# Causal latent attention with top-two mixture-of-experts and layer norm

A Trainium2 kernel in raw Bass, and a series of changes to it. Each change is traced through the code, then its result is given.

The kernel works in phases: `weight_phase` folds weights, `attention_phase` runs the attention units through four `ring` banks, three score banks and `o_ps`, `routing_phase` assigns tokens to slots, `expert_phase` runs the expert layers on the slots, and `combine_phase` merges the results. Each phase gives every engine that it uses its own instruction queue, and explicit semaphores order the engines against each other and against buffer reuse. In `attention_phase` one list of items, ordered by `PLACES`, drives all queues, and each item that uses `ring` has a number in `ring_place`. `combine_phase` treats 64 tiles as 16 groups of `CG` = 4: the sync engine loads `x1` into three buffers, GpSimd gathers two expert rows per token into `y` and adds a bias into `xb`, the vector engine mixes and takes moments, and the scalar engine computes roots and writes the normalized output.

## The inputs

The reference program's inputs, by name, type and shape:

~~~text
L0_attn_x: float32 [8, 1024, 256]
L0_attn_c_attn_w: float32 [768, 256]
L0_attn_c_attn_b: float32 [768]
L0_attn_q2l_w: float32 [32, 16]
L0_attn_q2l_b: float32 [32]
L0_attn_kv2l_w: float32 [32, 16]
L0_attn_kv2l_b: float32 [32]
L0_attn_l2o_w: float32 [16, 32]
L0_attn_l2o_b: float32 [16]
L0_attn_wqk_w: float32 [32, 32]
L0_attn_wqk_b: float32 [32]
L0_attn_cproj_w: float32 [256, 256]
L0_attn_cproj_b: float32 [256]
L0_ffn_gate_w: float32 [256, 8]
L0_ffn_w1: float32 [8, 256, 512]
L0_ffn_b1: float32 [8, 512]
L0_ffn_ln1_g: float32 [8, 512]
L0_ffn_ln1_b: float32 [8, 512]
L0_ffn_w2: float32 [8, 512, 256]
L0_ffn_b2: float32 [8, 256]
L0_ffn_ln_g: float32 [256]
L0_ffn_ln_b: float32 [256]
~~~

## The kernel

This version passes the check below. Parts that the changes do not touch are left out, as marked.

~~~python
from contextlib import ExitStack
import numpy as np
import concourse.bass as bass
from concourse import mybir
F32, F32R, BF16 = mybir.dt.float32, mybir.dt.float32r, mybir.dt.bfloat16
I32, U32 = mybir.dt.int32, mybir.dt.uint32
ACT = mybir.ActivationFunctionType
ALU = mybir.AluOpType
AX_X = mybir.AxisListType.X
P = 128
B, T, C = 8, 1024, 256
NH, HD, L = 16, 16, 32
HG = P // L
GROUPS = NH // HG
KC = C // P
TB = T // P
HALF = 512
E, H = 8, 512
FC = H // P
TILES = B * TB
MAX_TILES = 2 * TILES + E
HALF_TILES = MAX_TILES // 2
CG = 4
BF16_BITS = ("mask", "before", "ones")
EPS = 1e-5
NEG = -1e30
STEPS = [(0, (0, 1)), (0, (2, 3)), (1, (0, 1)), (1, (2, 3)), (1, (4, 5)), (1, (6, 7))]
DIAG_STEPS = (0, 1, 4, 5)
UNITS = GROUPS * B
VW = HD + 1
def weight_phase(nc, dram, wts, consts, lat_dram):
    with ExitStack() as ctx:
        sb = lambda name, shape, dt=F32: ctx.enter_context(nc.sbuf_tensor(name, shape, dt))
        sem = lambda name: ctx.enter_context(nc.semaphore(name))
# ... lines 35 to 50 left out
        lat_ps = [ctx.enter_context(nc.psum_tensor(f"lat_ps{i}", [P, HALF], F32)) for i in range(4)]
        vo_ps = [ctx.enter_context(nc.psum_tensor(f"vo_ps{i}", [P, HALF], F32)) for i in range(2)]
        m_ps = ctx.enter_context(nc.psum_tensor("m_ps", [P, HALF], F32))
        b_ps = ctx.enter_context(nc.psum_tensor("b_ps", [P, HALF], F32))
# ... lines 55 to 64 left out
        def _(sp):
            for dst, name in loads:
                sp.dma_start(dst[:], dram[name]).then_inc(loaded, 16)
            sp.wait_ge(split, 1)
            for g in range(GROUPS):
                for i, src in enumerate((lat_hi, lat_lo)):
                    sp.dma_start(lat_dram[g, :, :, :, i, :],
                                 src[:, :, :, P * g:P * g + P].bitcast(F32)).then_inc(lat_kept, 16)
            sp.wait_ge(lat_kept, 16 * 2 * GROUPS)
        @block.tensor
        def _(pe):
            pe.wait_ge(loaded, 16 * len(loads))
            for i in range(2):
                last = nc.tensor.matmul(m_ps[:, 0:P], kv_bd[:, i, :], lo_bd[:, i, :], start=i == 0, stop=i == 1)
            last.then_inc(m_done, 1)
            for kc in range(KC):
                for side in range(2):
                    for i in range(2):
                        nc.tensor.matmul(lat_ps[2 * kc + side][:, 2 * P * i:2 * P * i + 2 * P],
                                         wn[:, 2 * side + i, P * kc:P * kc + P], bd_lat[:, side, :],
                                         start=True, stop=True)
            for side in range(2):
                for g in range(GROUPS):
                    nc.tensor.matmul(b_ps[:, GROUPS * side + g:GROUPS * side + g + 1],
                                     bd_lat[:, side, P * (g % 2):P * (g % 2) + P],
                                     b_cols[:, 2 * side + g // 2:2 * side + g // 2 + 1], start=True, stop=True)
            pe.wait_ge(m_copied, 1)
            for kc in range(KC):
                for i in range(2):
                    nc.tensor.matmul(vo_ps[kc][:, P * i:P * i + P], wn[:, 4 + i, P * kc:P * kc + P], vo_m[:],
                                     start=True, stop=True)
            for i in range(2):
                cols = slice(2 * P + P * i, 2 * P + P * i + P)
                nc.tensor.matmul(b_ps[:, cols], vo_m[:], bv_rep[:, i, :], start=True, stop=False)
                nc.tensor.matmul(b_ps[:, cols], lo_bd[:, 0, :], kvb_rep[:, 0, :], start=False, stop=False)
                last = nc.tensor.matmul(b_ps[:, cols], lo_bd[:, 1, :], kvb_rep[:, 1, :], start=False, stop=True)
            last.then_inc(folded, 1)
            pe.wait_ge(vo_b_ready, 1)
            for i in range(2):
                last = nc.tensor.matmul(m_ps[:, 0:C], vo_b[:, i, :], wts["cproj"][:, i, :], start=i == 0, stop=i == 1)
            last.then_inc(zb_done, 1)
        @block.vector
        def _(dve):
            dve.wait_ge(m_done, 1)
            nc.vector.tensor_copy(vo_m[:], m_ps[:, 0:P]).then_inc(m_copied, 1)
            nc.vector.tensor_scalar(wts["wqk"][:], wqk_raw[:], L ** -0.5, None, ALU.mult)
            nc.vector.tensor_scalar(wts["q_bias"][:], qb_raw[:], L ** -0.5, None, ALU.mult)
            dve.wait_ge(folded, 1)
            nc.vector.tensor_scalar(vo_b[:].rearrange("p i c -> p (i c)"), b_ps[:, 2 * P:4 * P], lo_b[:, 0:1], None,
                                    ALU.add).then_inc(vo_b_ready, 1)
            for kc in range(KC):
                for side in range(2):
                    nc.vector.tensor_copy(lat_hi[:, kc, side, :], lat_ps[2 * kc + side][:]).then_inc(hi_ready, 1)
                nc.vector.tensor_copy(wts["vo_hi"][:, kc, :], vo_ps[kc][:, 0:C]).then_inc(hi_ready, 1)
            dve.wait_ge(hi_ready, 3 * KC)
            for kc in range(KC):
                for side in range(2):
                    nc.vector.tensor_tensor(lat_lo[:, kc, side, :], lat_ps[2 * kc + side][:],
                                            lat_hi[:, kc, side, :].bitcast(F32), ALU.subtract)
                nc.vector.tensor_tensor(wts["vo_lo"][:, kc, :], vo_ps[kc][:, 0:C],
                                        wts["vo_hi"][:, kc, :].bitcast(F32), ALU.subtract)
            for side in range(2):
                nc.vector.tensor_scalar(wts["lat_bias"][:, side, :], b_ps[:, GROUPS * side:GROUPS * side + GROUPS],
                                        lat_b[:, side:side + 1], None, ALU.add)
            dve.wait_ge(zb_done, 1)
            nc.vector.tensor_tensor(wts["z_bias"][:], m_ps[:, 0:C], cproj_b[:], ALU.add).then_inc(split, 1)
            dve.wait_ge(split, 1)
PLACES = {
    "LAT": (-51, 0), "Uq": (-50.5, 0.875), "SWAPq": (-47.5, 0), "ROPEq": (-45, 0), "WQ": (-41.5, 1.75),
    "QL": (-41.25, 1.625), "STACKq": (-35, 1.125), "Uk": (-42.75, 0.875), "SWAPk": (-42.25, 0), "ROPEk": (-36, 0.75),
    "KH": (-34, 1.5), "KL": (-33, 1.375), "STACKk": (-29.25, 7), "S": (-28, 22.375), "MT": (-6, 0), "MD": (-0.5, 0),
    "PV": (5, 2), "OE": (11.5, 15.875), "PACK": (26.25, 0), "RCP": (29.75, 0), "INV": (31.5, 0), "Y": (36.25, 0),
    "X": (-60, 1.75), "V": (-22.5, 0.875), "RES": (2, 0), "ZB": (11.5, 0), "C": (37.25, 1), "NORM": (48.25, 0),
    "NX": (52, 0.625), "ZT": (53, 1.125), "G": (55, 1.125), "STORE": (66.25, 0)}
def attention_phase(nc, dram, wts, consts, lat_dram, inv_dram, x1_dram, logits_dram):
    with ExitStack() as ctx:
        sb = lambda name, shape, dt=F32: ctx.enter_context(nc.sbuf_tensor(name, shape, dt))
        sem = lambda name: ctx.enter_context(nc.semaphore(name))
        lat_w = sb("lat_w", [P, KC, 2, 2, P], F32R)
        x_raw = sb("x_raw", [P, T])
        x_hi = sb("x_hi", [P, KC, T], F32R)
        x_lo = sb("x_lo", [P, KC, T], F32R)
        u = [sb(f"u{s}", [P, T]) for s in range(2)]
        u_rot = [sb(f"u_rot{s}", [P, T]) for s in range(2)]
        hi = u_rot
        q_stack = [sb("q_stack_a", [3 * L + 2, 2, HG, HALF], F32R), sb("q_stack_b", [3 * L + 2, 3, HG, HALF], F32R)]
# ... lines 151 to 170 left out
        ring = [ctx.enter_context(nc.psum_tensor(f"ring{i}", [P, HALF], F32)) for i in range(4)]
        sc = [ctx.enter_context(nc.psum_tensor(f"scores_T{i}", [P, HALF], F32)) for i in range(3)]
        o_ps = ctx.enter_context(nc.psum_tensor("o_ps", [P, HALF], F32))
# ... lines 174 to 207 left out
            def put(name, *items):
                first, pace = PLACES[name]
                at.extend((first + pace * i, it) for i, it in enumerate(items))
# ... lines 211 to 244 left out
        RING = ("S", "U", "WQ", "MT", "C", "ZT", "G", "V")
        ring_place = {it: i for i, it in enumerate(it for it in items if it[0] in RING)}
        def freed(it):
            kind = it[0]
            if kind == "S":
                return max_taken, 48 * it[1] + s_place[it[2:]] + 1
            if kind == "U":
                return u_ready[it[2]], 2 * it[1] + it[3] + 1
            if kind == "WQ":
                return q_lo_ready, 2 * it[1] + it[2] + 1
            if kind == "MT":
                return max_lo_ready, it[1] + 1
            if kind == "V":
                return v_ready, TB // 2 * it[1] + it[2] + 1
            signal = {"C": z_ready, "ZT": z_T_ready, "G": logits_ready}[kind]
            return signal, TB * it[1] + it[2] + 1
# ... lines 261 to 263 left out
        def _(sp):
            for it in items:
# ... lines 266 to 280 left out
                elif kind == "STACK":
# ... lines 282 to 288 left out
                    for i, src in enumerate(((hi[0], hi[0], u[0]), (hi[1], u[1], hi[1]))[side]):
                        sp.dma_start(dst[L * i:L * i + L].bitcast(F32), src[:, cols]).then_inc(stacked[side][part], 16)
                elif kind == "MD":
                    for i, (src, signal) in enumerate(((max_hi, max_hi_ready), (max_lo, max_lo_ready))):
                        sp.wait_ge(signal, n + 1)
                        for part in range(2):
                            sp.dma_start(q_stack[part][3 * L + i:3 * L + i + 1, row_buf(n, part)].bitcast(F32),
# ... lines 296 to 321 left out
                    sp.wait_ge(x1_ready, TB * n + TB)
                    sp.dma_start(x1_dram[n].rearrange("(tb p) c -> p tb c", p=P), z[:]).then_inc(x1_stored, 16)
                    sp.wait_ge(logits_ready, TB * n + TB)
                    sp.dma_start(logits_dram[n].rearrange("tb p e -> p tb e"), logits[:]).then_inc(logits_stored, 16)
            sp.wait_ge(x1_stored, 16 * B)
            sp.wait_ge(logits_stored, 16 * B)
        @block.tensor
        def _(pe):
            for it in items:
                kind, n = it[:2]
                if kind in RING:
                    place = ring_place[it]
                    out = ring[place % 4]
                    if place >= 4:
                        pe.wait_ge(*freed(ring_users[place - 4]))
                if kind == "B":
                    s, h = it[2:]
                    t = 2 * (24 * n + HG * s + h)
                    if s == 0 and h == 0:
                        pe.wait_ge(max_row, 64 * n + 64)
                        if n == 0:
                            pe.wait_ge(consts_set, 3)
                    c, blocks = step_blocks(s)
                    for j, (kb, q0, w, cols) in enumerate(blocks):
                        if t + j >= 3:
                            pe.wait_ge(exp_done, t + j - 2)
                        nc.tensor.matmul(sc[(t + j) % 3][:, HALF - w:HALF], k_stack[:, n % 2, h, P * kb:P * kb + P],
                                         q_stack[c][:, row_buf(n, c), h, q0 - HALF * c:q0 - HALF * c + w],
                                         start=True, stop=True).then_inc(sc_full, 1)
                elif kind == "PV":
                    s, j = it[2:]
# ... lines 353 to 363 left out
                    for h in range(HG):
                        last = nc.tensor.matmul(o_ps[32 * h:32 * h + VW, q0 - HALF * c:HALF],
                                                v_ones[:, b % 2, kb, HG * g + h, :], probs[:, s % 2, h, cols],
                                                start=kb == 0, stop=kb == 4 * c + 3)
                    last.then_inc(pv_done, 1)
                elif kind == "V":
                    if it[2] == 0:
                        pe.wait_ge(x_lo_ready, KC * (n + 1))
                    for j in range(2):
# ... lines 373 to 375 left out
                        for i, (a, w_, kc) in enumerate(terms):
                            last = nc.tensor.matmul(out[:, C * j:C * j + C], a[:, kc, t], w_[:, kc, :],
                                                    start=i == 0, stop=i == 5)
                    last.then_inc(ring_full, 1)
                elif kind == "U":
                    side, part = it[2:]
# ... lines 382 to 386 left out
                    for i, (w_, a, kc) in enumerate(terms):
                        last = nc.tensor.matmul(out[:], lat_w[:, kc, side, w_, :], a[:, kc, cols],
                                                start=i == 0, stop=i == 5)
                    last.then_inc(ring_full, 1)
                elif kind == "WQ":
                    part = it[2]
                    pe.wait_ge(rope_done[0], 2 * n + part + 1)
                    nc.tensor.matmul(out[:], wts["wqk"][:], u[0][:, HALF * part:HALF * part + HALF],
                                     start=True, stop=True).then_inc(ring_full, 1)
                elif kind == "S":
                    h, qb, part = it[2:]
# ... lines 398 to 405 left out
                    nc.tensor.matmul(out[:, 0:k1 - k0], q_stack[qb // 4][0:3 * L, row_buf(n, qb // 4), h, P * (qb % 4):P * (qb % 4) + P],
                                     k_stack[0:3 * L, n % 2, h, k0:k1], start=True, stop=True).then_inc(ring_full, 1)
                elif kind == "MT":
                    pe.wait_ge(max_taken, 48 * n + 48)
                    nc.tensor.transpose(out[0:HG * TB, 0:P], neg_max[:, n % 2, :],
                                        consts["ident"][:]).then_inc(ring_full, 1)
                elif kind == "C":
                    tb = it[2]
                    if tb == 0:
                        pe.wait_ge(y_ready, 2 * n + 2)
                    for i in range(2):
                        last = nc.tensor.matmul(out[:, 0:C], y_T[:, i, P * tb:P * tb + P], wts["cproj"][:, i, :],
                                                start=i == 0, stop=i == 1)
                    last.then_inc(ring_full, 1)
                elif kind == "ZT":
                    tb = it[2]
                    pe.wait_ge(x1_ready, TB * n + tb + 1)
                    for kc in range(KC):
                        last = nc.tensor.transpose(out[:, P * kc:P * kc + P], z[:, tb, P * kc:P * kc + P],
                                                   consts["ident"][:])
                    last.then_inc(ring_full, 1)
                elif kind == "G":
                    tb = it[2]
                    pe.wait_ge(z_T_ready, TB * n + tb + 1)
                    for kc in range(KC):
                        last = nc.tensor.matmul(out[:, 0:E], z_T[:, tb % 2, P * kc:P * kc + P],
                                                wts["gate"][:, kc, :], start=kc == 0, stop=kc == KC - 1)
                    last.then_inc(ring_full, 1)
        @block.scalar
        def _(act):
            for it in items:
# ... lines 437 to 449 left out
                elif kind == "U":
                    side, part = it[2:]
                    act.wait_ge(ring_full, place + 1)
                    if part == 0 and n:
                        for signal in stacked[side]:
                            act.wait_ge(signal, 48 * n)
                    nc.scalar.activation(u[side][:, HALF * part:HALF * part + HALF], src[:], ACT.Identity,
                                         bias=wts["lat_bias"][:, side, n % GROUPS:n % GROUPS + 1]
                                         ).then_inc(u_ready[side], 1)
                elif kind == "WQ":
                    cols = slice(HALF * it[2], HALF * it[2] + HALF)
                    act.wait_ge(ring_full, place + 1)
                    nc.scalar.activation(hi[0][:, cols].bitcast(F32R), src[:], ACT.Identity,
                                         bias=wts["q_bias"][:, 0:1]).then_inc(q_hi_ready, 1)
                elif kind == "KH":
                    cols = slice(HALF * it[2], HALF * it[2] + HALF)
                    act.wait_ge(rope_done[1], 2 * n + it[2] + 1)
                    nc.scalar.activation(hi[1][:, cols].bitcast(F32R), u[1][:, cols],
                                         ACT.Identity).then_inc(k_hi_ready, 1)
                elif kind == "MT":
                    act.wait_ge(ring_full, place + 1)
                    if n:
                        act.wait_ge(max_row, 64 * n)
                    nc.scalar.activation(max_hi[:], src[0:HG * TB, 0:P], ACT.Identity).then_inc(max_hi_ready, 1)
                elif kind == "OE":
                    c = it[2]
# ... lines 476 to 623 left out
def routing_phase(nc, dram, logits_dram, experts, routes, token_of_slot):
    with ExitStack() as ctx:
        sb = lambda name, shape, dt=F32: ctx.enter_context(nc.sbuf_tensor(name, shape, dt))
        sem = lambda name: ctx.enter_context(nc.semaphore(name))
# ... lines 628 to 652 left out
        within_ps = ctx.enter_context(nc.psum_tensor("within_ps", [P, HALF], F32))
        count_ps = ctx.enter_context(nc.psum_tensor("count_ps", [P, HALF], F32))
        tok_ps = ctx.enter_context(nc.psum_tensor("tok_ps", [P, HALF], F32))
# ... lines 656 to 671 left out
        def _(sp):
            for dst, name in table_loads:
                sp.dma_start(dst[:], dram[name]).then_inc(tables, 16)
            sp.dma_start(logits[:], logits_dram.rearrange("b t p e -> p (b t) e")).then_inc(logits_loaded, 16)
            sp.dma_start(b_raw[:], dram["b12"]).then_inc(b_loaded, 16)
            for name in ("ln1_g", "ln1_b"):
                sp.dma_start(experts[name][:], dram[name]).then_inc(ln1_loaded, 16)
            sp.wait_ge(zero_set, 1)
            sp.dma_start(token_of_slot.rearrange("(p s) o -> p (s o)", p=P), zero_ids[:]).then_inc(zeroed, 16)
            for i, (w, e) in enumerate(parts):
                if i >= 2:
                    sp.wait_ge(w_lo_ready, i - 1)
                sp.dma_start(w_raw[i % 2][:], dram[w][:, e, :]).then_inc(w_loaded[i % 2], 16)
            sp.wait_ge(scattered, 16 * 2 * TILES)
            sp.dma_start(tok_rows[:], token_of_slot.rearrange("(a s p) o -> s a (p o)", a=2, p=P)).then_inc(
                tok_loaded, 16)
            sp.wait_ge(b_zeroed, 1)
            sp.wait_ge(b_split, 1)
            for i, part in enumerate((b_hi, b_lo)):
                sp.dma_start(experts["b"][i:i + 1].bitcast(F32), part[:].bitcast(F32)).then_inc(b_kept, 16)
            sp.wait_ge(b_kept, 32)
            sp.wait_ge(ln1_loaded, 32)
        @block.tensor
        def _(pe):
            pe.wait_ge(tables, 16 * len(table_loads))
            pe.wait_ge(pos_ready, 1)
            flat = chosen[:].rearrange("p t e -> p (t e)")
            nc.tensor.matmul(within_ps[:], before[:], flat, start=True, stop=True)
            nc.tensor.matmul(count_ps[:], ones[:], flat, start=True, stop=True).then_inc(counted, 1)
            pe.wait_ge(tok_f_ready, 1)
            for a in range(2):
                last = nc.tensor.transpose(tok_ps[:, HALF_TILES * a:HALF_TILES * (a + 1)], tok_f[:, a, :],
                                           routes["ident"][0:HALF_TILES, 0:HALF_TILES])
            last.then_inc(tok_turned, 1)
        @block.scalar
        def _(act):
            act.wait_ge(diff_ready, 1)
            nc.scalar.activation(tmp1[:], tmp1[:], ACT.Exp).then_inc(exp_ready, 1)
            for i, (w, e) in enumerate(parts):
                act.wait_ge(w_loaded[i % 2], 16 * (i // 2 + 1))
                nc.scalar.activation(of_expert(experts[w + "_hi"], e), w_raw[i % 2][:],
                                     ACT.Identity).then_inc(w_hi_ready, 1)
        @block.gpsimd
        def _(pool):
            nc.gpsimd.memset(zero_ids[:], 0).then_inc(zero_set, 1)
            pool.wait_ge(zeroed, 16)
            pool.wait_ge(tables, 16 * len(table_loads))
            pool.wait_ge(pos_ready, 2)
            for k in range(2):
                for j in range(TILES):
                    nc.gpsimd.indirect_dma_start(
                        token_of_slot, bass.IndirectOffsetOnAxis(routes["slot"][:, k, j:j + 1], 0),
                        ids[:, j:j + 1], None).then_inc(scattered, 16)
# ... lines 725 to 727 left out
            def then(ins):
                steps[0] += 1
                ins.then_inc(step, 1)
                dve.wait_ge(step, steps[0])
            def over_tiles(a):
                return a[:].unsqueeze(2).to_broadcast(full)
# ... lines 734 to 805 left out
def expert_phase(nc, experts, routes, x1_rows, y_rows):
    with ExitStack() as ctx:
        sb = lambda name, shape, dt=F32: ctx.enter_context(nc.sbuf_tensor(name, shape, dt))
        sem = lambda name: ctx.enter_context(nc.semaphore(name))
# ... lines 810 to 821 left out
        ps = lambda name: [ctx.enter_context(nc.psum_tensor(f"{name}{a}", [P, HALF], F32)) for a in range(2)]
# ... lines 823 to 835 left out
        def _(pool):
            pool.wait_ge(half_set, 1)
            for k in range(-5, MAX_TILES):
                if tile(k + 5):
                    j = k + 5
                    if j >= 4:
                        pool.wait_ge(xt_full, j - 3)
                    nc.gpsimd.indirect_dma_start(
                        x_in[j % 4][:], None, x1_rows,
                        bass.IndirectOffsetOnAxis(routes["token"][:, j // HALF_TILES, j % HALF_TILES:j % HALF_TILES + 1], 0)
                    ).then_inc(x_in_loaded[j % 4], 16)
                if tile(k + 1):
                    j = k + 1
                    pool.wait_ge(ve_done, j + 1)
                    nc.gpsimd.tensor_tensor(h_rstd[j % 2][:], h_ve[j % 2][:], routes["minus_half"][:],
                                            ALU.pow).then_inc(rstd_done, 1)
        @block.sync
        def _(sp):
            for k in range(MAX_TILES):
                sp.wait_ge(y_ready, k + 1)
                sp.dma_start(y_rows[P * k:P * k + P, :], y_out[k % 2][:]).then_inc(y_stored[k % 2], 16)
            for a in range(2):
                sp.wait_ge(y_stored[a], 16 * HALF_TILES)
        @block.tensor
        def _(pe):
            def expert(j):
                return pe.value_load(routes["expert"][0:1, j:j + 1], min_val=0, max_val=E - 1)
            for k in range(-3, MAX_TILES + 1):
                if tile(k):
# ... lines 865 to 867 left out
                    for f in range(FC):
                        last = nc.tensor.transpose(ht_ps[k % 2][:, P * f:P * f + P], h_norm[k % 2][:, P * f:P * f + P],
                                                   routes["ident"][:])
                    last.then_inc(ht_full, 1)
                if tile(k - 1):
                    j = k - 1
# ... lines 874 to 883 left out
                    nc.tensor.matmul(y_ps[j % 2][:, 0:C], routes["ones2"][:], experts["b"][:, bass.ds(e, 1), H:H + C],
                                     start=False, stop=True).then_inc(y_full, 1)
                if tile(k + 3):
                    j = k + 3
# ... lines 888 to 890 left out
                    for kc in range(KC):
                        last = nc.tensor.transpose(xt_ps[j % 2][:, P * kc:P * kc + P], x_in[j % 4][:, P * kc:P * kc + P],
                                                   routes["ident"][:])
                    last.then_inc(xt_full, 1)
                if tile(k + 2):
                    j = k + 2
# ... lines 897 to 904 left out
                    nc.tensor.matmul(h_ps[j % 2][:], routes["ones2"][:], experts["b"][:, bass.ds(e, 1), 0:H],
                                     start=False, stop=True).then_inc(h_full, 1)
        @block.scalar
        def _(act):
            for k in range(-3, MAX_TILES + 1):
                if tile(k):
                    e = act.value_load(routes["expert"][0:1, k:k + 1], min_val=0, max_val=E - 1)
                    act.wait_ge(ht_full, k + 1)
                    if k >= 2:
                        act.wait_ge(g_lo_ready, 2 * (k - 1))
                        act.wait_ge(y_full, k - 1)
                    for i, part in enumerate(pairs):
                        for f in range(part.start, part.stop):
                            nc.scalar.activation(g[k % 2][:, f, :], ht_ps[k % 2][:, P * f:P * f + P], ACT.Gelu,
                                                 bias=experts["ln1_b"][:, f, bass.ds(e, 1)],
                                                 scale=experts["ln1_g"][:, f, bass.ds(e, 1)]).then_inc(g_done, 1)
                        act.wait_ge(g_done, FC * k + part.stop)
                        nc.scalar.activation(g_hi[k % 2][:, part, :], g[k % 2][:, part, :],
                                             ACT.Identity).then_inc(g_hi_ready, 1)
                if tile(k - 1):
                    j = k - 1
                    act.wait_ge(y_full, j + 1)
                    if j >= 2:
                        act.wait_ge(y_stored[j % 2], 16 * (j // 2))
                    nc.scalar.activation(y_out[j % 2][:], y_ps[j % 2][:, 0:C], ACT.Identity).then_inc(y_ready, 1)
                if tile(k + 3):
                    j = k + 3
                    act.wait_ge(xt_full, j + 1)
                    if j >= 2:
                        act.wait_ge(h_full, j - 1)
                    nc.scalar.activation(x_hi[j % 2][:].rearrange("p k t -> p (k t)"), xt_ps[j % 2][:, 0:C],
                                         ACT.Identity).then_inc(xe_hi_ready, 1)
        @block.vector
        def _(dve):
            nc.vector.memset(routes["minus_half"][:], -0.5).then_inc(half_set, 1)
            def split_g(k, i):
                part = pairs[i]
                dve.wait_ge(g_hi_ready, 2 * k + i + 1)
                nc.vector.tensor_tensor(g_lo[k % 2][:, part, :], g[k % 2][:, part, :],
                                        g_hi[k % 2][:, part, :].bitcast(F32), ALU.subtract).then_inc(g_lo_ready, 1)
            for k in range(-3, MAX_TILES + 1):
                if tile(k + 2):
                    j = k + 2
                    dve.wait_ge(xe_hi_ready, j + 1)
                    nc.vector.tensor_tensor(x_lo[j % 2][:].rearrange("p k t -> p (k t)"), xt_ps[j % 2][:, 0:C],
                                            x_hi[j % 2][:].rearrange("p k t -> p (k t)").bitcast(F32),
                                            ALU.subtract).then_inc(xe_lo_ready, 1)
                if tile(k + 1):
                    j = k + 1
                    dve.wait_ge(h_full, j + 1)
                    nc.vector.bn_stats(h_stats[j % 2][:], h_ps[j % 2][:]).then_inc(stats_done, 1)
                    dve.wait_ge(stats_done, j + 1)
                    nc.vector.bn_aggr(h_mv[j % 2][:], h_stats[j % 2][:]).then_inc(mv_done, 1)
                    dve.wait_ge(mv_done, j + 1)
                    nc.vector.tensor_scalar(h_ve[j % 2][:], h_mv[j % 2][:, 1:2], EPS, None, ALU.add).then_inc(ve_done, 1)
                if tile(k):
                    split_g(k, 0)
                if tile(k + 1):
                    j = k + 1
                    dve.wait_ge(rstd_done, j + 1)
                    if j >= 2:
                        dve.wait_ge(ht_full, j - 1)
                    nc.vector.tensor_scalar(h_norm[j % 2][:], h_ps[j % 2][:], h_mv[j % 2][:, 0:1], h_rstd[j % 2][:, 0:1],
                                            ALU.subtract, ALU.mult).then_inc(h_norm_ready, 1)
                if tile(k):
                    split_g(k, 1)
def combine_phase(nc, dram, routes, x1_dram, y_rows, out):
    with ExitStack() as ctx:
        sb = lambda name, shape, dt=F32: ctx.enter_context(nc.sbuf_tensor(name, shape, dt))
        sem = lambda name: ctx.enter_context(nc.semaphore(name))
        n_groups = TILES // CG
        y = [[sb(f"y{k}_{a}", [P, CG, C]) for a in range(3)] for k in range(2)]
        x1 = [sb(f"x1_{a}", [P, CG, C]) for a in range(3)]
        xb = [sb(f"xb_{a}", [P, CG, C]) for a in range(2)]
        f = [sb(f"f_{a}", [P, CG, C]) for a in range(2)]
        v = [sb(f"v_{a}", [P, CG, C]) for a in range(2)]
        o = [sb(f"o_{a}", [P, CG, C]) for a in range(2)]
        g_rep, b_rep = sb("ln_g_rep", [P, C]), sb("ln_b_rep", [P, C])
        stats = sb("c_stats", [P, 2, CG, 6])
        mv = sb("c_mv", [P, 2, 2, CG, 2])
        ve = sb("c_ve", [P, 2, CG])
        sd = sb("c_sd", [P, 2, CG])
        guess, err = sb("c_guess", [P, 2, CG]), sb("c_err", [P, 2, CG])
        rstd = sb("c_rstd", [P, 2, 2, CG])
        nmr = sb("c_nmr", [P, 2, CG])
        gb_loaded = sem("gb_loaded")
        x1_loaded = [sem(f"x1_loaded{a}") for a in range(3)]
        y_loaded = [sem(f"y_loaded{a}") for a in range(3)]
        xb_ready, mixed_one, mixed = sem("xb_ready"), sem("mixed_one"), sem("mixed")
        stats_done = [sem("c_stats_done0"), sem("c_stats_done1")]
        mv_done = [sem("c_mv_done0"), sem("c_mv_done1")]
        ve_done = [sem("c_ve_done0"), sem("c_ve_done1")]
        sd_done = [sem("c_sd_done0"), sem("c_sd_done1")]
        guessed = [sem("c_guessed0"), sem("c_guessed1")]
        rstd_done = [sem("c_rstd_done0"), sem("c_rstd_done1")]
        scaled, v_done, nmr_done, out_ready = sem("c_scaled"), sem("v_done"), sem("nmr_done"), sem("out_ready")
        stored = [sem("stored0"), sem("stored1")]
        tiles_of = lambda m: m.rearrange("(n t p) c -> n p t c", t=CG, p=P)
        block = ctx.enter_context(nc.Block())
        @block.sync
        def _(sp):
            sp.dma_start(g_rep[:], dram["ln_g"]).then_inc(gb_loaded, 16)
            sp.dma_start(b_rep[:], dram["ln_b"]).then_inc(gb_loaded, 16)
            for n in range(n_groups + 3):
                if n < n_groups:
                    if n >= 3:
                        sp.wait_ge(mixed_one, CG * (n - 2))
                        sp.wait_ge(xb_ready, n - 2)
                    sp.dma_start(x1[n % 3][:], tiles_of(x1_dram)[n]).then_inc(x1_loaded[n % 3], 16)
                if n >= 3:
                    m = n - 3
                    sp.wait_ge(out_ready, CG * (m + 1))
                    sp.dma_start(tiles_of(out)[m], o[m % 2][:]).then_inc(stored[m % 2], 16)
            for a in range(2):
                sp.wait_ge(stored[a], 16 * n_groups // 2)
        @block.gpsimd
        def _(pool):
            pool.wait_ge(gb_loaded, 32)
            def add_bias(n):
                pool.wait_ge(x1_loaded[n % 3], 16 * (n // 3 + 1))
                if n >= 2:
                    pool.wait_ge(v_done, CG * (n - 1))
                nc.gpsimd.tensor_tensor(xb[n % 2][:], x1[n % 3][:], b_rep[:].unsqueeze(1).to_broadcast([P, CG, C]),
                                        ALU.add).then_inc(xb_ready, 1)
            for n in range(n_groups + 1):
                if n < n_groups:
                    if n >= 3:
                        pool.wait_ge(mixed, CG * (n - 2))
                    for t in range(CG):
                        for k in range(2):
                            nc.gpsimd.indirect_dma_start(
                                y[k][n % 3][:, t, :], None, y_rows,
                                bass.IndirectOffsetOnAxis(routes["slot"][:, k, CG * n + t:CG * n + t + 1], 0)
                            ).then_inc(y_loaded[n % 3], 16)
                if n >= 1:
                    add_bias(n - 1)
        @block.vector
        def _(dve):
            def first(n):
                a, d = n % 3, n % 2
                dve.wait_ge(x1_loaded[a], 16 * (n // 3 + 1))
                dve.wait_ge(y_loaded[a], 16 * 2 * CG * (n // 3 + 1))
                for t in range(CG):
                    j = CG * n + t
                    nc.vector.scalar_tensor_tensor(out=f[d][:, t, :], in0=y[0][a][:, t, :],
                                                   scalar=routes["weight"][:, 0, j:j + 1], in1=x1[a][:, t, :],
                                                   op0=ALU.mult, op1=ALU.add).then_inc(mixed_one, 1)
                for t in range(CG):
                    j = CG * n + t
                    dve.wait_ge(mixed_one, CG * n + t + 1)
                    nc.vector.scalar_tensor_tensor(out=f[d][:, t, :], in0=y[1][a][:, t, :],
                                                   scalar=routes["weight"][:, 1, j:j + 1], in1=f[d][:, t, :],
                                                   op0=ALU.mult, op1=ALU.add).then_inc(mixed, 1)
                moments(0, n, f[d], mixed)
            def moments(i, n, src, signal):
                d = n % 2
                for t in range(CG):
                    dve.wait_ge(signal, CG * n + t + 1)
                    nc.vector.bn_stats(stats[:, i, t, :], src[:, t, :]).then_inc(stats_done[i], 1)
                for t in range(CG):
                    dve.wait_ge(stats_done[i], CG * n + t + 1)
                    nc.vector.bn_aggr(mv[:, i, d, t, :], stats[:, i, t, :]).then_inc(mv_done[i], 1)
                dve.wait_ge(mv_done[i], CG * n + CG)
                nc.vector.tensor_scalar(ve[:, i, :], mv[:, i, d, :, 1], EPS, None, ALU.add).then_inc(ve_done[i], 1)
            def invert(i, n):
                dve.wait_ge(sd_done[i], n + 1)
                nc.vector.reciprocal(guess[:, i, :], sd[:, i, :]).then_inc(guessed[i], 1)
                dve.wait_ge(guessed[i], 3 * n + 1)
                nc.vector.tensor_tensor(err[:, i, :], ve[:, i, :], guess[:, i, :], ALU.mult).then_inc(guessed[i], 1)
                dve.wait_ge(guessed[i], 3 * n + 2)
                nc.vector.scalar_tensor_tensor(out=err[:, i, :], in0=err[:, i, :], scalar=-0.5, in1=guess[:, i, :],
                                               op0=ALU.mult, op1=ALU.mult).then_inc(guessed[i], 1)
                dve.wait_ge(guessed[i], 3 * n + 3)
                nc.vector.scalar_tensor_tensor(out=rstd[:, i, n % 2, :], in0=err[:, i, :], scalar=1.5,
                                               in1=guess[:, i, :], op0=ALU.add, op1=ALU.mult).then_inc(rstd_done[i], 1)
            def second(n):
                d = n % 2
                for t in range(CG):
                    nc.vector.scalar_tensor_tensor(out=v[d][:, t, :], in0=f[d][:, t, :], scalar=mv[:, 0, d, t, 0:1],
                                                   in1=g_rep[:], op0=ALU.subtract, op1=ALU.mult).then_inc(scaled, 1)
                dve.wait_ge(rstd_done[0], n + 1)
                dve.wait_ge(xb_ready, n + 1)
                for t in range(CG):
                    dve.wait_ge(scaled, CG * n + t + 1)
                    nc.vector.scalar_tensor_tensor(out=v[d][:, t, :], in0=v[d][:, t, :],
                                                   scalar=rstd[:, 0, d, t:t + 1], in1=xb[d][:, t, :],
                                                   op0=ALU.mult, op1=ALU.add).then_inc(v_done, 1)
                moments(1, n, v[d], v_done)
            def third(n):
                d = n % 2
                invert(1, n)
                dve.wait_ge(rstd_done[1], n + 1)
                nc.vector.scalar_tensor_tensor(out=nmr[:, d, :], in0=mv[:, 1, d, :, 0], scalar=-1.0,
                                               in1=rstd[:, 1, d, :], op0=ALU.mult, op1=ALU.mult).then_inc(nmr_done, 1)
            dve.wait_ge(gb_loaded, 32)
            for n in range(n_groups + 1):
                if n < n_groups:
                    if n >= 2:
                        dve.wait_ge(v_done, CG * (n - 1))
                        dve.wait_ge(sd_done[0], n)
                    first(n)
                if n >= 1:
                    third(n - 1)
                if n < n_groups:
                    invert(0, n)
                    if n >= 2:
                        dve.wait_ge(out_ready, CG * (n - 1))
                    second(n)
        @block.scalar
        def _(act):
            def root(i, n):
                act.wait_ge(ve_done[i], n + 1)
                nc.scalar.activation(sd[:, i, :], ve[:, i, :], ACT.Sqrt).then_inc(sd_done[i], 1)
            for n in range(n_groups + 1):
                if n < n_groups:
                    if n >= 1:
                        act.wait_ge(rstd_done[0], n)
                    root(0, n)
                if n >= 1:
                    m, d = n - 1, (n - 1) % 2
                    act.wait_ge(nmr_done, m + 1)
                    if m >= 2:
                        act.wait_ge(stored[d], 16 * (m // 2))
                    for t in range(CG):
                        nc.scalar.activation(o[d][:, t, :], v[d][:, t, :], ACT.Identity,
                                             bias=nmr[:, d, t:t + 1], scale=rstd[:, 1, d, t:t + 1]).then_inc(out_ready, 1)
                if n < n_groups:
                    root(1, n)
def attention_weights(ctx, nc, routes):
    sb = lambda name, shape, dt=F32: ctx.enter_context(nc.sbuf_tensor(name, shape, dt))
# ... lines 1135 to 1140 left out
def build(nc, dram, out):
    dram = {k: ap.bitcast(BF16) if k in BF16_BITS else ap for k, ap in dram.items()}
    x1 = nc.dram_tensor("x1", (B, T, C), F32).ap()
    logits = nc.dram_tensor("gate_logits", (B, TB, P, E), F32).ap()
    token_of_slot = nc.dram_tensor("token_of_slot", (MAX_TILES * P, 1), I32).ap()
    y_rows = nc.dram_tensor("y_rows", (MAX_TILES * P, C), F32).ap()
    lat = nc.dram_tensor("lat_split", (GROUPS, P, KC, 2, 2, P), F32).ap()
    inv = nc.dram_tensor("inv_sums", (UNITS, HG, T), F32).ap()
    with ExitStack() as ctx:
        sb = lambda name, shape, dt=F32: ctx.enter_context(nc.sbuf_tensor(name, shape, dt))
# ... lines 1151 to 1156 left out
        with ExitStack() as ffn:
            sb = lambda name, shape, dt=F32: ffn.enter_context(nc.sbuf_tensor(name, shape, dt))
# ... lines 1159 to 1184 left out
def latent_rows():
    p = np.arange(P)
    return 2 * (p % (P // 2) // HG) + p // (P // 2), p % HG
def rope_tables():
# ... lines 1189 to 1191 left out
    sin = np.repeat(np.sin(freq), 2, axis=1).T * np.tile(np.array([-1, 1], np.float32), L // 2)[:, None]
# ... lines 1193 to 1199 left out
def bf16_bits(a):
    return (np.ascontiguousarray(a, dtype=np.float32).view(np.uint32) >> 16).astype(np.uint16)
def layouts(i):
# ... lines 1203 to 1213 left out
    d = {
# ... lines 1215 to 1221 left out
        "kvb_rep": rows(np.repeat(np.tile(a["L0_attn_kv2l_b"], 8)[:, None], P, 1)),
        "lo_b": np.tile(a["L0_attn_l2o_b"], 8)[:, None],
# ... lines 1224 to 1230 left out
def kernel(**inputs):
# ... lines 1232 to 1235 left out
    dram = {k: nc.dram_tensor("in_" + k, v.shape, mybir.dt.from_np(v.dtype), kind="ExternalInput").ap()
            for k, v in arrays.items()}
    out = nc.dram_tensor("out", (B, T, C), F32, kind="ExternalOutput").ap()
# ... lines 1239 to 1242 left out
~~~

## The check

Each version is built for the chip and then run in the instruction-level simulator with its race detector on. The run must end, and the outputs must be finite and agree with the reference within bounds. A version can fail by a data race (a PSUM bank conflict among them), a semaphore race, a deadlock, NaN or inf, wrong values, a read of memory that it has not written, or a refusal by the build. The simulator fills memory that was never written with NaN and refuses most reads of bytes that still belong to an earlier tile.

## Change 1, to the kernel above

~~~diff
--- before.py
+++ after.py
@@ -1008,7 +1008,7 @@
             for n in range(n_groups + 3):
                 if n < n_groups:
                     if n >= 3:
-                        sp.wait_ge(mixed_one, CG * (n - 2))
+                        sp.wait_ge(mixed, CG * (n - 2))
                         sp.wait_ge(xb_ready, n - 2)
                     sp.dma_start(x1[n % 3][:], tiles_of(x1_dram)[n]).then_inc(x1_loaded[n % 3], 16)
                 if n >= 3:
~~~

The sync engine's reload of `x1[n % 3]` in `combine_phase` now waits for `mixed` instead of `mixed_one` to reach `CG * (n - 2)`. Two things are to be checked: whether that count of `mixed` implies that every vector read of the old `x1[n % 3]` has finished, and whether `mixed` can reach it without anything the sync queue issues only after this wait.

The buffer `x1[n % 3]` held group n - 3. In the vector queue the first loop of `first` reads it as `in1=x1[a][:, t, :]`, and each of its four instructions increments `mixed_one`. The second loop reads `y[1]` and `f`, increments `mixed`, and has `dve.wait_ge(mixed_one, CG * n + t + 1)` before each instruction. For group n - 3 the last such wait is for 4(n - 2), which is every `mixed_one` instruction issued by then. A `mixed` count of 4(n - 2) needs an instruction behind that wait, so all four reads are complete. The GpSimd read stays covered by `sp.wait_ge(xb_ready, n - 2)`.

For n = 3 the count is 4, from group 0, whose loads precede this wait and whose gathers wait only for `gb_loaded`. For n of 4 or more, sync has already passed `sp.wait_ge(out_ready, CG * (m + 1))` with m = n - 4. The scalar queue writes that output behind `root(0, n - 3)`, which needs `moments` of group n - 3 and so `mixed` at 4(n - 2). The count is there before the wait is reached.

Verdict: it passes the check.

Result: the version passed the check.

## Change 2, on top of change 1

~~~diff
--- before.py
+++ after.py
@@ -976,7 +976,7 @@
         y = [[sb(f"y{k}_{a}", [P, CG, C]) for a in range(3)] for k in range(2)]
         x1 = [sb(f"x1_{a}", [P, CG, C]) for a in range(3)]
         xb = [sb(f"xb_{a}", [P, CG, C]) for a in range(2)]
-        f = [sb(f"f_{a}", [P, CG, C]) for a in range(2)]
+        diag = [sb(f"diag_{a}", [P, CG, 2, P]) for a in range(2)]
         v = [sb(f"v_{a}", [P, CG, C]) for a in range(2)]
         o = [sb(f"o_{a}", [P, CG, C]) for a in range(2)]
         g_rep, b_rep = sb("ln_g_rep", [P, C]), sb("ln_b_rep", [P, C])
@@ -987,10 +987,13 @@
         guess, err = sb("c_guess", [P, 2, CG]), sb("c_err", [P, 2, CG])
         rstd = sb("c_rstd", [P, 2, 2, CG])
         nmr = sb("c_nmr", [P, 2, CG])
-        gb_loaded = sem("gb_loaded")
+        f_ps = [[ctx.enter_context(nc.psum_tensor(f"f_ps{a}_{i}", [P, HALF], F32)) for i in range(CG // 2)]
+                for a in range(3)]
+        f = lambda n, t: f_ps[n % 3][t // 2][:, C * (t % 2):C * (t % 2) + C]
+        gb_loaded, diag_ready = sem("gb_loaded"), sem("diag_ready")
         x1_loaded = [sem(f"x1_loaded{a}") for a in range(3)]
         y_loaded = [sem(f"y_loaded{a}") for a in range(3)]
-        xb_ready, mixed_one, mixed = sem("xb_ready"), sem("mixed_one"), sem("mixed")
+        xb_ready, mixed = sem("xb_ready"), sem("mixed")
         stats_done = [sem("c_stats_done0"), sem("c_stats_done1")]
         mv_done = [sem("c_mv_done0"), sem("c_mv_done1")]
         ve_done = [sem("c_ve_done0"), sem("c_ve_done1")]
@@ -1038,29 +1041,29 @@
                             ).then_inc(y_loaded[n % 3], 16)
                 if n >= 1:
                     add_bias(n - 1)
+        @block.tensor
+        def _(pe):
+            for n in range(n_groups):
+                pe.wait_ge(x1_loaded[n % 3], 16 * (n // 3 + 1))
+                pe.wait_ge(diag_ready, 2 * CG * (n + 1))
+                pe.wait_ge(y_loaded[n % 3], 16 * 2 * CG * (n // 3 + 1))
+                if n >= 3:
+                    pe.wait_ge(scaled, CG * (n - 2))
+                for t in range(CG):
+                    nc.tensor.matmul(f(n, t), routes["ident"][:], x1[n % 3][:, t, :], start=True, stop=False)
+                    for k in range(2):
+                        last = nc.tensor.matmul(f(n, t), diag[n % 2][:, t, k, :], y[k][n % 3][:, t, :],
+                                                start=False, stop=k == 1)
+                    last.then_inc(mixed, 1)
         @block.vector
         def _(dve):
             def first(n):
-                a, d = n % 3, n % 2
-                dve.wait_ge(x1_loaded[a], 16 * (n // 3 + 1))
-                dve.wait_ge(y_loaded[a], 16 * 2 * CG * (n // 3 + 1))
-                for t in range(CG):
-                    j = CG * n + t
-                    nc.vector.scalar_tensor_tensor(out=f[d][:, t, :], in0=y[0][a][:, t, :],
-                                                   scalar=routes["weight"][:, 0, j:j + 1], in1=x1[a][:, t, :],
-                                                   op0=ALU.mult, op1=ALU.add).then_inc(mixed_one, 1)
-                for t in range(CG):
-                    j = CG * n + t
-                    dve.wait_ge(mixed_one, CG * n + t + 1)
-                    nc.vector.scalar_tensor_tensor(out=f[d][:, t, :], in0=y[1][a][:, t, :],
-                                                   scalar=routes["weight"][:, 1, j:j + 1], in1=f[d][:, t, :],
-                                                   op0=ALU.mult, op1=ALU.add).then_inc(mixed, 1)
-                moments(0, n, f[d], mixed)
+                moments(0, n, lambda t: f(n, t), mixed)
             def moments(i, n, src, signal):
                 d = n % 2
                 for t in range(CG):
                     dve.wait_ge(signal, CG * n + t + 1)
-                    nc.vector.bn_stats(stats[:, i, t, :], src[:, t, :]).then_inc(stats_done[i], 1)
+                    nc.vector.bn_stats(stats[:, i, t, :], src(t)).then_inc(stats_done[i], 1)
                 for t in range(CG):
                     dve.wait_ge(stats_done[i], CG * n + t + 1)
                     nc.vector.bn_aggr(mv[:, i, d, t, :], stats[:, i, t, :]).then_inc(mv_done[i], 1)
@@ -1080,7 +1083,7 @@
             def second(n):
                 d = n % 2
                 for t in range(CG):
-                    nc.vector.scalar_tensor_tensor(out=v[d][:, t, :], in0=f[d][:, t, :], scalar=mv[:, 0, d, t, 0:1],
+                    nc.vector.scalar_tensor_tensor(out=v[d][:, t, :], in0=f(n, t), scalar=mv[:, 0, d, t, 0:1],
                                                    in1=g_rep[:], op0=ALU.subtract, op1=ALU.mult).then_inc(scaled, 1)
                 dve.wait_ge(rstd_done[0], n + 1)
                 dve.wait_ge(xb_ready, n + 1)
@@ -1089,7 +1092,7 @@
                     nc.vector.scalar_tensor_tensor(out=v[d][:, t, :], in0=v[d][:, t, :],
                                                    scalar=rstd[:, 0, d, t:t + 1], in1=xb[d][:, t, :],
                                                    op0=ALU.mult, op1=ALU.add).then_inc(v_done, 1)
-                moments(1, n, v[d], v_done)
+                moments(1, n, lambda t: v[d][:, t, :], v_done)
             def third(n):
                 d = n % 2
                 invert(1, n)
@@ -1115,7 +1118,18 @@
             def root(i, n):
                 act.wait_ge(ve_done[i], n + 1)
                 nc.scalar.activation(sd[:, i, :], ve[:, i, :], ACT.Sqrt).then_inc(sd_done[i], 1)
+            def diagonals(n):
+                if n >= 2:
+                    act.wait_ge(mixed, CG * (n - 1))
+                for t in range(CG):
+                    for k in range(2):
+                        j = CG * n + t
+                        nc.scalar.activation(diag[n % 2][:, t, k, :], routes["ident"][:], ACT.Identity,
+                                             scale=routes["weight"][:, k, j:j + 1]).then_inc(diag_ready, 1)
+            diagonals(0)
             for n in range(n_groups + 1):
+                if n + 1 < n_groups:
+                    diagonals(n + 1)
                 if n < n_groups:
                     if n >= 1:
                         act.wait_ge(rstd_done[0], n)
~~~

The weighted sum `f` moves from two vector passes to accumulating matmuls with scaled identities `diag`, and stays in `f_ps`, two tiles to a bank. Two things are to be checked: whether the vector engine's `bn_stats` never reads a bank of `f_ps` while the tensor engine writes it, and whether the waits of `diagonals` on `mixed` can always be met from where they stand in the scalar queue.

A PSUM bank holds 512 fp32 columns and `C` is 256, so `f` puts tiles 0 and 1 of a group in the two halves of `f_ps[n % 3][0]`. The tensor engine issues three matmuls for tile 0, the third with `last.then_inc(mixed, 1)`, and the three for tile 1 follow with no wait between. For group 0 and t = 0, `dve.wait_ge(signal, CG * n + t + 1)` asks for a `mixed` count of 1, which tile 0 alone supplies. `bn_stats` then reads columns 0 to 255 of `f_ps[0][0]` while tile 1's matmuls write columns 256 to 511, and nothing orders the two. The Trainium skill's page "PSUM — Partial Sum Buffer" states that two engines on one bank and quadrant collide even at disjoint columns, without arbitration.

In scalar iteration n, `diagonals(n + 1)` waits for `mixed` at 4n, groups up to n - 1. Those groups' diagonals are issued earlier in the scalar queue, and the `scaled` count they need ends at group n - 4, so this place holds. The unordered bank access remains, and on a chip the colliding read can return wrong data.

Verdict: it fails with a data race.

Result: the version failed with a data race.

~~~text
PsumBankConflict: PSUM bank conflict (core 0): DVE READ(f_ps0_0) and the earlier PE WRITE(f_ps0_0) both use PSUM bank 0, partitions 0-31, and nothing orders them: the earlier instruction is PE instruction #9816 and engine DVE is only synchronized with PE instructions through #9813. Two engines may not access one 2048-byte PSUM bank within the same 32-partition quadrant at the same time, reads included and whether or not their bytes overlap (here partitions 0-127 on PE and 0-127 on DVE): the bank is one single-ported RAM per partition and the hardware does not arbitrate. On trn2 the NEFF runs to completion and NRT reports TRAINIUM_NC_ERROR_TYPE_PSUM_COLLISION (NRT_EXEC_COMPLETED_WITH_ERR, code 1004), a colliding read can return corrupted data and a colliding Activation or DVE write is mostly dropped; measured for every pairing of a PE write, an Activation read or write and a DVE read or write in one block, clean across quadrants and across banks. Order the two with a semaphore wait, or put them on different banks. (neuron-cc's scheduler fences such pairs, in a pass concourse does not run; Tile serializes the accesses to each PSUM bank.)
[cut]
~~~

## Change 3, on top of change 1

~~~diff
--- before.py
+++ after.py
@@ -976,7 +976,7 @@
         y = [[sb(f"y{k}_{a}", [P, CG, C]) for a in range(3)] for k in range(2)]
         x1 = [sb(f"x1_{a}", [P, CG, C]) for a in range(3)]
         xb = [sb(f"xb_{a}", [P, CG, C]) for a in range(2)]
-        f = [sb(f"f_{a}", [P, CG, C]) for a in range(2)]
+        diag = [sb(f"diag_{a}", [P, CG, 2, P]) for a in range(2)]
         v = [sb(f"v_{a}", [P, CG, C]) for a in range(2)]
         o = [sb(f"o_{a}", [P, CG, C]) for a in range(2)]
         g_rep, b_rep = sb("ln_g_rep", [P, C]), sb("ln_b_rep", [P, C])
@@ -987,10 +987,13 @@
         guess, err = sb("c_guess", [P, 2, CG]), sb("c_err", [P, 2, CG])
         rstd = sb("c_rstd", [P, 2, 2, CG])
         nmr = sb("c_nmr", [P, 2, CG])
-        gb_loaded = sem("gb_loaded")
+        f_ps = [[ctx.enter_context(nc.psum_tensor(f"f_ps{a}_{i}", [P, HALF], F32)) for i in range(CG // 2)]
+                for a in range(3)]
+        f = lambda n, t: f_ps[n % 3][t // 2][:, C * (t % 2):C * (t % 2) + C]
+        gb_loaded, diag_ready = sem("gb_loaded"), sem("diag_ready")
         x1_loaded = [sem(f"x1_loaded{a}") for a in range(3)]
         y_loaded = [sem(f"y_loaded{a}") for a in range(3)]
-        xb_ready, mixed_one, mixed = sem("xb_ready"), sem("mixed_one"), sem("mixed")
+        xb_ready, mixed = sem("xb_ready"), sem("mixed")
         stats_done = [sem("c_stats_done0"), sem("c_stats_done1")]
         mv_done = [sem("c_mv_done0"), sem("c_mv_done1")]
         ve_done = [sem("c_ve_done0"), sem("c_ve_done1")]
@@ -1038,29 +1041,29 @@
                             ).then_inc(y_loaded[n % 3], 16)
                 if n >= 1:
                     add_bias(n - 1)
+        @block.tensor
+        def _(pe):
+            for n in range(n_groups):
+                pe.wait_ge(x1_loaded[n % 3], 16 * (n // 3 + 1))
+                pe.wait_ge(diag_ready, 2 * CG * (n + 1))
+                pe.wait_ge(y_loaded[n % 3], 16 * 2 * CG * (n // 3 + 1))
+                if n >= 3:
+                    pe.wait_ge(scaled, CG * (n - 2))
+                for t in range(CG):
+                    nc.tensor.matmul(f(n, t), routes["ident"][:], x1[n % 3][:, t, :], start=True, stop=False)
+                    for k in range(2):
+                        last = nc.tensor.matmul(f(n, t), diag[n % 2][:, t, k, :], y[k][n % 3][:, t, :],
+                                                start=False, stop=k == 1)
+                    last.then_inc(mixed, 1)
         @block.vector
         def _(dve):
             def first(n):
-                a, d = n % 3, n % 2
-                dve.wait_ge(x1_loaded[a], 16 * (n // 3 + 1))
-                dve.wait_ge(y_loaded[a], 16 * 2 * CG * (n // 3 + 1))
-                for t in range(CG):
-                    j = CG * n + t
-                    nc.vector.scalar_tensor_tensor(out=f[d][:, t, :], in0=y[0][a][:, t, :],
-                                                   scalar=routes["weight"][:, 0, j:j + 1], in1=x1[a][:, t, :],
-                                                   op0=ALU.mult, op1=ALU.add).then_inc(mixed_one, 1)
-                for t in range(CG):
-                    j = CG * n + t
-                    dve.wait_ge(mixed_one, CG * n + t + 1)
-                    nc.vector.scalar_tensor_tensor(out=f[d][:, t, :], in0=y[1][a][:, t, :],
-                                                   scalar=routes["weight"][:, 1, j:j + 1], in1=f[d][:, t, :],
-                                                   op0=ALU.mult, op1=ALU.add).then_inc(mixed, 1)
-                moments(0, n, f[d], mixed)
+                moments(0, n, lambda t: f(n, t), mixed)
             def moments(i, n, src, signal):
                 d = n % 2
                 for t in range(CG):
-                    dve.wait_ge(signal, CG * n + t + 1)
-                    nc.vector.bn_stats(stats[:, i, t, :], src[:, t, :]).then_inc(stats_done[i], 1)
+                    dve.wait_ge(signal, CG * n + (t + 1, t // 2 * 2 + 2)[i == 0])
+                    nc.vector.bn_stats(stats[:, i, t, :], src(t)).then_inc(stats_done[i], 1)
                 for t in range(CG):
                     dve.wait_ge(stats_done[i], CG * n + t + 1)
                     nc.vector.bn_aggr(mv[:, i, d, t, :], stats[:, i, t, :]).then_inc(mv_done[i], 1)
@@ -1080,7 +1083,7 @@
             def second(n):
                 d = n % 2
                 for t in range(CG):
-                    nc.vector.scalar_tensor_tensor(out=v[d][:, t, :], in0=f[d][:, t, :], scalar=mv[:, 0, d, t, 0:1],
+                    nc.vector.scalar_tensor_tensor(out=v[d][:, t, :], in0=f(n, t), scalar=mv[:, 0, d, t, 0:1],
                                                    in1=g_rep[:], op0=ALU.subtract, op1=ALU.mult).then_inc(scaled, 1)
                 dve.wait_ge(rstd_done[0], n + 1)
                 dve.wait_ge(xb_ready, n + 1)
@@ -1089,7 +1092,7 @@
                     nc.vector.scalar_tensor_tensor(out=v[d][:, t, :], in0=v[d][:, t, :],
                                                    scalar=rstd[:, 0, d, t:t + 1], in1=xb[d][:, t, :],
                                                    op0=ALU.mult, op1=ALU.add).then_inc(v_done, 1)
-                moments(1, n, v[d], v_done)
+                moments(1, n, lambda t: v[d][:, t, :], v_done)
             def third(n):
                 d = n % 2
                 invert(1, n)
@@ -1115,7 +1118,18 @@
             def root(i, n):
                 act.wait_ge(ve_done[i], n + 1)
                 nc.scalar.activation(sd[:, i, :], ve[:, i, :], ACT.Sqrt).then_inc(sd_done[i], 1)
+            def diagonals(n):
+                if n >= 2:
+                    act.wait_ge(mixed, CG * (n - 1))
+                for t in range(CG):
+                    for k in range(2):
+                        j = CG * n + t
+                        nc.scalar.activation(diag[n % 2][:, t, k, :], routes["ident"][:], ACT.Identity,
+                                             scale=routes["weight"][:, k, j:j + 1]).then_inc(diag_ready, 1)
+            diagonals(0)
             for n in range(n_groups + 1):
+                if n + 1 < n_groups:
+                    diagonals(n + 1)
                 if n < n_groups:
                     if n >= 1:
                         act.wait_ge(rstd_done[0], n)
~~~

The weighted sum `f` moves to matmuls with `diag` into `f_ps`, two tiles to a bank, and the first `bn_stats` pass waits on `mixed` by pairs of tiles. Two things are to be checked: whether each `mixed` wait covers all matmuls into the bank being read, and whether the `scaled` wait covers every vector read of a bank before group `n` overwrites it.

Each tensor of `f_ps` is 512 fp32 columns, one bank, and `f` puts tiles 0 and 1 in the first of a set and tiles 2 and 3 in the second. `mixed` rises once per tile, on its third matmul. With i = 0 the wait adds 2, 2, 4 and 4 to 4n, so reads of the first bank wait for six matmuls and reads of the second for twelve. The Trainium skill's page "TensorE: Matmul & The Clock Gate" states that matmuls complete in program order, so each count covers every matmul into its bank. `start=True` on an odd tile clears written bits, not data, and the even tile's sum is already closed.

Group n overwrites set `n % 3` after `scaled` reaches 4(n - 2), the four subtracting reads of group n - 3. Those stand behind `invert(0, n - 3)`, whose `sd_done[0]` follows `ve_done[0]`, `mv_done[0]` and `stats_done[0]` for all four tiles, so that group's `bn_stats` reads are complete too. This chain uses matmuls only up to group n - 3, ahead of the wait in the tensor queue.

Verdict: it passes the check.

Result: the version passed the check.
